# A change to a kernel

A Trainium2 kernel in raw Bass. Each change is traced through the code before it is run; then its result is given, and at the end why.

## The inputs

From the reference program:

~~~python
kernel_name = 'mk_adaln_d1_jaxref_r4_f33fa8'
_drawn_inputs = setup_inputs
def setup_inputs(seed: int=0):
    np.random.seed(seed)
    _w = jnp.asarray
    def _L0_attn_setup():
        import jax, jax.numpy as jnp
        import numpy as np
        B, T, C, H = (4, 1024, 512, 16)
        Dh = C // H
        def _feature_map(x):
            return jax.nn.elu(x) + 1.0
        key = jax.random.key(seed)
        ks = jax.random.split(key, 7)
        s = 0.02
        return {'x': jax.random.normal(ks[0], (B, T, C), dtype=jnp.float32), 'cos': jax.random.uniform(ks[1], (T, Dh), dtype=jnp.float32), 'sin': jax.random.uniform(ks[2], (T, Dh), dtype=jnp.float32), 'Wq': jax.random.normal(ks[3], (C, C), dtype=jnp.float32) * s, 'Wk': jax.random.normal(ks[4], (C, C), dtype=jnp.float32) * s, 'Wv': jax.random.normal(ks[5], (C, C), dtype=jnp.float32) * s, 'Wo': jax.random.normal(ks[6], (C, C), dtype=jnp.float32) * s}
    _L0_attn_in = _L0_attn_setup()
    def _L0_ffn_setup():
        import jax, jax.numpy as jnp
        import numpy as np
        IN_F, OUT_F = (512, 512)
        N_EXPERTS, RANK, TOP_K = (8, 128, 2)
        key = jax.random.key(seed)
        k_x, k_r, k_a, k_b = jax.random.split(key, 4)
        hidden_states = jax.random.normal(k_x, (4, 1024, IN_F), dtype=jnp.float32)
        router_w = jax.random.normal(k_r, (IN_F, N_EXPERTS), dtype=jnp.float32) * IN_F ** (-0.5)
        Wa = jax.random.normal(k_a, (N_EXPERTS, IN_F, RANK), dtype=jnp.float32) * IN_F ** (-0.5)
        Wb = jax.random.normal(k_b, (N_EXPERTS, RANK, OUT_F), dtype=jnp.float32) * RANK ** (-0.5)
        return {'hidden_states': hidden_states, 'router_w': router_w, 'Wa': Wa, 'Wb': Wb}
    _L0_ffn_in = _L0_ffn_setup()
    _L0_c = _w((lambda *s: np.random.randn(*s).astype(np.float32) * 0.05)(2, 512))
    _L0_wmod = _w((lambda *s: np.random.randn(*s).astype(np.float32) * 0.05)(512, 6 * 512) * 512 ** (-0.5))
    _d = {'L0_attn_x': _L0_attn_in['x'], 'L0_attn_cos': _L0_attn_in['cos'], 'L0_attn_sin': _L0_attn_in['sin'], 'L0_attn_Wq': _L0_attn_in['Wq'], 'L0_attn_Wk': _L0_attn_in['Wk'], 'L0_attn_Wv': _L0_attn_in['Wv'], 'L0_attn_Wo': _L0_attn_in['Wo'], 'L0_ffn_router_w': _L0_ffn_in['router_w'], 'L0_ffn_Wa': _L0_ffn_in['Wa'], 'L0_ffn_Wb': _L0_ffn_in['Wb'], 'L0_c': _L0_c, 'L0_wmod': _L0_wmod}
    _x0 = _d['L0_attn_x']
    _d['L0_attn_x'] = jax.random.normal(jax.random.fold_in(jax.random.key(seed), 1), (2, 1024, 512), dtype=_x0.dtype)
    del _x0
    return _d
def setup_inputs(seed=0):
    import zlib
    import numpy as np
    out = dict(_drawn_inputs(seed))
    spreads = {}
    factors = {'L0_attn_Wq': 8.0, 'L0_attn_Wk': 8.0, 'L0_attn_Wv': 6.904, 'L0_attn_Wo': 7.57}
    for name, (base, spread) in spreads.items():
        noise = np.random.default_rng([zlib.crc32(name.encode()), seed]).standard_normal(out[name].shape)
        drawn = base * np.exp(spread * noise) if base else spread * noise
        out[name] = jnp.asarray(drawn.astype(out[name].dtype))
    for name, factor in factors.items():
        out[name] = (out[name] * factor).astype(out[name].dtype)
    return out
~~~

## The kernel

This version passes the check below. Parts that the changes do not touch are left out, as marked.

~~~python
from contextlib import ExitStack
import concourse.bass as bass
from concourse import mybir
ALU = mybir.AluOpType
ACT = mybir.ActivationFunctionType
AX = mybir.AxisListType
F32 = mybir.dt.float32
F32R = mybir.dt.float32r
U32 = mybir.dt.uint32
P = 128
LN_EPS = 1e-5
DEN_EPS = 1e-6
# ... lines 13 to 15 left out
CA, SA, SB, CB, GA, GB = range(6)
IN_WMOD = [1, 0, 3, 4, 2, 5]
Q, K, V = range(3)
def adaln_block(nc, x, c_cols, wq, wk, wv, wo, router, wa, wb, wmod, out):
    TOK, C = x.shape
    B = c_cols.shape[2]
    E, R, _ = wb.shape
    KC = C // P
    NT = TOK // P
    TB = NT // B
    DH = 32
    H = C // DH
    NB = E * R // C
# ... lines 29 to 35 left out
    ROW = C * 4
    WQKV_AT = BASE
    WO_AT = WQKV_AT + 2 * 3 * KC * ROW
    XQ_AT = WO_AT + KC * ROW
    U_AT = XQ_AT + NT * ROW
    WA_AT = U_AT + 2 * B * KC * ROW
    MODS_AT = WA_AT + 2 * KC * NB * ROW
    STAGE_AT = MODS_AT + 6 * B * ROW
    SMALL_AT = STAGE_AT + 13 * ROW
    def at(name, shape, dt, offset):
        return nc.alloc_sbuf_tensor_at(name, shape, dt, offset=offset)
    w_hi = at("w_hi", [P, 3, KC, C], F32R, WQKV_AT)
    w_lo = at("w_lo", [P, 3, KC, C], F32R, WQKV_AT + 3 * KC * ROW)
    ROWLEN = C + 2
    G = 2
    TG = NT // G
    CAP = TG * P
    BLOCKS = 2 * TG + E - 1
# ... lines 54 to 60 stand in the diff
        block_end[0] += -(-n * width * 4 // 32) * 32
        return t
    x_blk = block_row("x_blk", XBLK, ROWLEN)
    wa_blk = block_row("wa_blk", WBLK, KC * R)
# ... lines 65 to 74 stand in the diff
    m_hi = at("m_hi", [P, B, KC, C], F32R, U_AT)
    m_lo = at("m_lo", [P, B, KC, C], F32R, U_AT + B * KC * ROW)
    wa_f = at("wa_f", [P, KC, E * R], F32, WA_AT + KC * NB * ROW)
    ROWS = 3
    rows = at("rows", [P, ROWS, 2, ROWLEN], F32, WA_AT)
    h2T = at("h2T", [P, C], F32, WA_AT + 2 * ROWS * ROWLEN * 4 + 16)
    wmod_raw = at("wmod_raw", [P, 6, KC, C], F32, U_AT)
    raw = at("w_raw", [P, 3, KC, C], F32, WQKV_AT + 3 * KC * ROW)
    mods = at("mods", [P, 6, B, C], F32, MODS_AT)
    def stage(name, n, dt=F32, rows=1, shape=None):
        return at(name, shape or [P, rows * C], dt, STAGE_AT + n * ROW)
# ... lines 86 to 107 left out
    def small(name, shape, dt=F32):
        n = 1
        for d in shape[1:]:
            n *= d
        t = at(name, shape, dt, small_end[0])
        small_end[0] += -(-n * 4 // 32) * 32
        return t
# ... lines 115 to 147 left out
    counting = small("counting", [P, 32], U32)
# ... lines 149 to 151 left out
    base_u = small("base_u", [P, G * E], U32)
    base_row = small("base_row", [P, G, E])
    cum_init = small("cum_init", [P, G, E])
    token_no = small("token_no", [P, 2, NT], U32)
    own = small("own", [P, 2, E])
    own_sum = small("own_sum", [P, E])
    cum = small("cum", [P, E])
    picked = small("picked", [P, 2, E])
    slot = small("slot", [P, 2, 2], U32)
    slot_f = small("slot_f", [P, 2])
    ex_count = small("ex_count", [P, E])
    ex_blocks = small("ex_blocks", [P, E])
    ex_end = small("ex_end", [P, E])
    blk_expert_f = small("blk_expert_f", [P, BLOCKS])
# ... lines 166 to 169 left out
    blk_expert = small("blk_expert", [P, NBLK], U32)
    blk_row = small("blk_row", [P, NBLK], U32)
    blk_mask = small("blk_mask", [P, NBLK], U32)
    blk_to = small("blk_to", [P, NBLK], U32)
    slots = nc.dram_tensor("slots", [G * E * CAP, ROWLEN], F32, kind="Internal").ap()
    wa_by = nc.dram_tensor("wa_by", [E * P, KC * R], F32, kind="Internal").ap()
    parts = nc.dram_tensor("parts", [2 * TOK, C], F32, kind="Internal").ap()
    parts_t = parts.rearrange("(n p) c -> p n c", p=P)
    with ExitStack() as ctx:
# ... lines 179 to 187 left out
        def sem(name):
            return ctx.enter_context(nc.semaphore(name))
        c_in, wo_in, router_in, wa_in, wb_in = (sem(s) for s in ("c_in", "wo_in", "router_in", "wa_in", "wb_in"))
# ... lines 191 to 200 left out
        gate_step, gates_ready, wo_gated = sem("gate_step"), sem("gates_ready"), sem("wo_gated")
# ... lines 202 to 213 left out
        attn_mm, x1_ready = sem("attn_mm"), sem("x1_ready")
# ... lines 215 to 217 left out
            sem(s) for s in ("logit_mm", "logits_ready", "top2_step", "gap_ready", "ratio_ready"))
        own_ready, pos_mm, picked_ready, slot_ready, cum_ready = (
# ... lines 220 to 226 stand in the diff
        blk_in = [sem(f"blk_in{n}") for n in range(XBLK)]
        blk_out = [sem(f"blk_out{n}") for n in range(YBLK)]
        wa_copied = sem("wa_copied")
# ... lines 230 to 236 stand in the diff
        sp_passed, pool_passed, dve_passed, act_passed, pe_passed = (
            sem(s) for s in ("sp_passed", "pool_passed", "dve_passed", "act_passed", "pe_passed"))
# ... lines 239 to 251 left out
        TABLE = 15
# ... lines 253 to 259 stand in the diff
            for r, s in enumerate(sems):
# ... lines 261 to 266 stand in the diff
        block = ctx.enter_context(nc.Block())
        @block.sync
        def _(sp):
            def load_wmod(n):
                j = IN_WMOD[n]
                return sp.dma_start(wmod_raw[:, n, :, :], chunked(wmod[:, cols(j, C)]))
            def load_wo(b):
                return sp.dma_start(wo_f[:], chunked(wo)).then_inc(wo_in, 16)
            sp.dma_start(c_sb[:], c_cols).then_inc(c_in, 16)
            for n, arrived in ((CA, ca_in), (SA, sa_in)):
                for g in range(2):
                    k = slice(g * KC // 2, (g + 1) * KC // 2)
                    sp.dma_start(wmod_raw[:, n, k, :], chunked(wmod[:, cols(IN_WMOD[n], C)])[:, k, :]).then_inc(arrived[g], 16)
            sp.dma_start(xq[:, 0, :], x_t[:, 0, :]).then_inc(x_in[0], 16)
            for j, w in ((K, wk), (V, wv), (Q, wq)):
                sp.dma_start(raw[:, j, :, :], chunked(w)).then_inc(w_in[j], 16)
                if j == V:
                    sp.dma_start(xq[:, 1, :], x_t[:, 1, :]).then_inc(x_in[1], 16)
            load_wmod(SB).then_inc(sb_in, 16)
            sp.dma_start(xq[:, 2:TB, :], x_t[:, 2:TB, :]).then_inc(x_in[2], 16)
            for n in (CB, GA, GB):
                load_wmod(n).then_inc(wmod_in, 16)
            load_wo(0)
# ... lines 290 to 303 stand in the diff
                sp.wait_ge(qz_ready, n + 1)
                wait(sp, x1_ready, n - 1)
                sp.dma_start(xq[:, n, :], x_t[:, n, :]).then_inc(x_again[n % 2], 16)
            def store(n):
                sp.wait_ge(out_ready, n + 1)
                sp.dma_start(out_t[:, n, :], xq[:, n, :]).then_inc(out_done, 16)
            def load_block(s):
                if s % BLOCKS == 0:
                    g = s // BLOCKS
                    sp.wait_ge(tables_ready, g + 1)
                    in_all(sp, scattered, TG * (g + 1), 32)
                if s >= XBLK:
                    sp.wait_ge(xT_mm, s - XBLK + 1)
                    sp.wait_ge(to_ready, s - XBLK + 1)
                    sp.wait_ge(y_ready, s - XBLK + 1)
                first = sp.value_load(blk_row[0:1, s:s + 1], min_val=0, max_val=G * E * CAP - P)
                sp.dma_start(x_blk[:, s % XBLK, :], slots[bass.ds(first, P), :]).then_inc(blk_in[s % XBLK], 16)
            def load_wa(s):
                if s == 0:
                    sp.wait_ge(wa_sorted, 16 * KC)
                if s >= WBLK:
                    sp.wait_ge(up_mm, s - WBLK + 1)
                e = sp.value_load(blk_expert[0:1, s:s + 1], min_val=0, max_val=E - 1)
                sp.dma_start(wa_blk[:, s % WBLK, :], wa_by[bass.ds(e * P, P), :]).then_inc(wa_blk_in[s % WBLK], 16)
            def load_ahead(s):
# ... lines 329 to 334 left out
                if (s + 3) // BLOCKS == g:
# ... lines 336 to 348 stand in the diff
            sp.dma_start(wb_f[:].rearrange("p (e c) -> p e c", c=C), wb.rearrange("e r c -> r e c")).then_inc(wb_in, 16)
            for i in range(TB - 1, NT + 1):
                a, b, c = SLOT_BATCHES.get(i, NO_SLOTS)
                if a is not None:
                    load_ahead(a)
                if i + 1 < NT:
                    reload_x(i + 1)
# ... lines 356 to 373 stand in the diff
        @block.gpsimd
        def _(pool):
            nc.gpsimd.memset(ident[:], 1.0).then_inc(const_step, 1)
            pool.wait_ge(const_step, 1)
            nc.gpsimd.affine_select(out=ident[:], in_=ident[:], compare_op=ALU.is_equal, fill=0.0, base=0,
# ... lines 379 to 381 left out
            def routing_constants():
                nc.gpsimd.affine_select(out=before_it[:], in_=ones[:], compare_op=ALU.is_gt, fill=0.0, base=0,
                                        pattern=[[1, P]], channel_multiplier=-1).then_inc(route_consts, 1)
                nc.gpsimd.iota(counting[:], pattern=[[1, 32]], base=0, channel_multiplier=0).then_inc(route_step, 1)
                nc.gpsimd.iota(base_u[:], pattern=[[CAP, G * E]], base=0, channel_multiplier=0).then_inc(route_step, 1)
# ... lines 387 to 395 left out
                nc.gpsimd.tensor_scalar(steps_128[:], count_f[:, 0:E], float(P), None, ALU.mult).then_inc(route_consts, 1)
# ... lines 397 to 400 left out
            def inverse_std(m):
                pool.wait_ge(stats_ready, m + 1)
                wait_apart(pool, pool_passed, h_ready, m)
                nc.gpsimd.tensor_scalar(var_eps[:], mean_var[:, 1:2], LN_EPS, None, ALU.add).then_inc(var_ready, 1)
                pool.wait_ge(var_ready, m + 1)
                nc.gpsimd.tensor_tensor(rstd[:], var_eps[:], minus_half[:], ALU.pow).then_inc(rstd_ready, 1)
            def inverse_std_2(n):
                pool.wait_ge(stats2_ready, n + 1)
                wait(pool, h2_ready, n)
                nc.gpsimd.tensor_scalar(var_eps_2[:], mean_var_2[:, 1:2], LN_EPS, None, ALU.add).then_inc(var2_ready, 1)
# ... lines 411 to 413 left out
            def add_k(i, first):
# ... lines 415 to 417 left out
                    nc.gpsimd.tensor_copy(k_acc[:], k_sb[:]).then_inc(k_added, 1)
# ... lines 419 to 429 stand in the diff
                                        ALU.subtract).then_inc(mod_lo_ready, 1)
            for b in range(B):
                i = b * TB
                inverse_std(i + 1)
                if b == 0:
# ... lines 435 to 438 left out
                    with pool.Fori(2, GA + 1) as t:
# ... lines 440 to 443 left out
                    inverse_std(GA + 2)
                    for t in (GA, GA + 1):
# ... lines 446 to 448 left out
                    routing_constants()
# ... lines 450 to 457 stand in the diff
                wait_apart(pool, pool_passed, logits_ready, n)
                nc.gpsimd.tensor_scalar(sq_floor[:], sq_sum[:], NORM_FLOOR * NORM_FLOOR, None, ALU.max).then_inc(sq_floored, 1)
# ... lines 460 to 467 stand in the diff
                    if k == 1:
                        pool.wait_ge(row_copied, n + 1)
                    nc.gpsimd.indirect_dma_start(
                        out=slots[:, :], out_offset=bass.IndirectOffsetOnAxis(ap=slot[:, n % 2, k:k + 1], axis=0),
                        in_=rows[:, n % ROWS, k, :], in_offset=None).then_inc(scattered[n % ROWS], 16)
            def scatter_block(s):
                pool.wait_ge(y_ready, s + 1)
                pool.wait_ge(to_ready, s + 1)
                nc.gpsimd.indirect_dma_start(
                    out=parts[:, :], out_offset=bass.IndirectOffsetOnAxis(ap=blk_to[:, s:s + 1], axis=0),
# ... lines 478 to 486 stand in the diff
            def step(i):
                a, b, c = SLOT_BATCHES.get(i, NO_SLOTS)
                t = i + TB + 1
# ... lines 490 to 498 stand in the diff
                    if s is not None:
# ... lines 500 to 506 stand in the diff
            for i in range(NT + 1):
                step(i)
# ... lines 509 to 517 stand in the diff
            act.wait_ge(c_in, 16)
# ... lines 519 to 522 left out
            def spread_mod(u, bank, n, b):
                wait_apart(act, act_passed, mod_mm, u + 1)
                nc.scalar.activation(mods[:, n, b, :], bank[:], ACT.Identity,
                                     bias=mod_bias[:, bass.ds(n, 1)]).then_inc(mod_ready, 1)
# ... lines 527 to 562 left out
            def tile(i, row=None, k_done=False, d=None):
# ... lines 564 to 568 left out
                if d is not None:
# ... lines 570 to 572 left out
                if d is not None:
                    split_mod(d, 0)
                if d is not None:
                    split_mod(d + 1, 1)
                phi_parts_q(i)
            def sum_k_out(b):
# ... lines 579 to 584 stand in the diff
                    nc.scalar.activation(m_hi[:, b, j, :], m_ps[b][j][:], ACT.Copy).then_inc(m_hi_ready, 1)
# ... lines 586 to 588 left out
            act.wait_ge(wmod_in, 16 * 3)
# ... lines 590 to 595 stand in the diff
            phi_parts_k(TB)
            split_m(0)
            def split_qz(n):
                act.wait_ge(qz_transposed, n + 1)
                wait(act, attn_mm, n)
                nc.scalar.activation(qzT_hi[:], t_ps[:], ACT.Copy).then_inc(qzT_hi_ready, 1)
# ... lines 602 to 605 left out
            def square_sum(n):
                act.wait_ge(h2_ready, n + 1)
                wait(act, norm_ready, n)
                if n >= ROWS:
                    act.wait_ge(scattered[n % ROWS], 32 * (n // ROWS))
                nc.scalar.activation(rows[:, n % ROWS, 1, 0:C], rows[:, n % ROWS, 0, 0:C], ACT.Square, accum_out=sq_sum[:]).then_inc(sq_ready, 1)
            def copy_row(n):
                act.wait_ge(sq_ready, n + 1)
                nc.scalar.activation(rows[:, n % ROWS, 1, 0:C], rows[:, n % ROWS, 0, 0:C], ACT.Copy).then_inc(row_copied, 1)
# ... lines 615 to 625 left out
            def weigh_y(s):
# ... lines 627 to 629 left out
                if s >= YBLK:
# ... lines 631 to 636 stand in the diff
                if (s + 1) % BLOCKS:
# ... lines 638 to 641 left out
            def step(i):
# ... lines 643 to 646 left out
                if t < NT:
# ... lines 648 to 657 stand in the diff
                    split_m(1)
                if b is not None:
# ... lines 660 to 670 left out
                if c is not None:
# ... lines 672 to 674 left out
            split_qz(0)
            phi_parts_q(TB)
            for i in range(NT + 1):
                step(i)
# ... lines 679 to 687 stand in the diff
            dve.wait_ge(const_ready, 1)
# ... lines 689 to 701 left out
            nc.vector.tensor_scalar(exp_c[:], exp_c[:], 1.0, None, ALU.add).then_inc(silu_step, 1)
# ... lines 703 to 705 left out
            nc.vector.tensor_tensor(silu_c[:], exp_c[:], c_sb[:], ALU.mult).then_inc(silu_ready, 1)
            dve.wait_ge(silu_ready, 1)
            nc.vector.tensor_tensor(silu_wide[:], ones[:].unsqueeze(1).broadcast_to((P, KC, P)),
                                    silu_c[:, :, 1].unsqueeze(2).broadcast_to((P, KC, P)), ALU.mult).then_inc(silu_wide_ready, 1)
# ... lines 710 to 782 left out
            def phi_k(i):
# ... lines 784 to 786 left out
                nc.vector.scalar_tensor_tensor(out=k_sb[:], in0=exp_k[:], scalar=1.0, in1=relu_k[:],
                                               op0=ALU.min, op1=ALU.add).then_inc(k_ready, 1)
            def phi_q(i):
                dve.wait_ge(q_parts, i + 1)
                nc.vector.scalar_tensor_tensor(out=xq[:, i, :], in0=exp_q[:], scalar=1.0, in1=relu_q[:],
                                               op0=ALU.min, op1=ALU.add).then_inc(q_ready, 1)
            def tile(i, b, d=None, row=None, gates=None):
                next_norm(i + 1, b)
                if gates is not None:
                    dve.wait_ge(mod_ready, B * (gates + GA + 1))
                    floor_gate(B * gates, gates + GA, 0)
                phi_k(i)
                if row is not None:
                    mod_sums(d, row, range(B))
                if gates is not None:
# ... lines 802 to 807 stand in the diff
                nc.vector.tensor_tensor(kv_sb[:].rearrange("p (j e) -> p j e", e=P),
                                        kv_ps[:].rearrange("p (j e) -> p j e", e=P),
                                        head_mask[:].unsqueeze(1).broadcast_to((P, KC, P)),
                                        ALU.mult).then_inc(kv_ready, 1)
# ... lines 812 to 824 left out
                tile(t, 0, B * t, t + 1)
# ... lines 826 to 831 stand in the diff
            rest_of_m(0)
            phi_k(TB)
            def normalise_q(n):
                ksum = mods[:, CA, n // TB, :]
                wait(dve, q_ksum_ready, n)
                nc.vector.tensor_tensor(q_ksum[:], xq[:, n, :], ksum, ALU.mult).then_inc(q_ksum_ready, 1)
                dve.wait_ge(q_ksum_ready, n + 1)
                nc.vector.tensor_reduce(den[:], q_ksum[:].rearrange("p (h d) -> p h d", d=DH), AX.X,
                                        ALU.add).then_inc(den_step, 1)
                dve.wait_ge(den_step, 3 * n + 1)
                nc.vector.tensor_scalar(den_eps[:], den[:], DEN_EPS, None, ALU.add).then_inc(den_step, 1)
# ... lines 843 to 846 left out
                nc.vector.tensor_tensor(qz[:].rearrange("p (h d) -> p h d", d=DH),
                                        xq[:, n, :].rearrange("p (h d) -> p h d", d=DH),
                                        z[:].unsqueeze(2).broadcast_to((P, H, DH)), ALU.mult).then_inc(qz_ready, 1)
# ... lines 850 to 852 left out
            def add_attention(n):
                dve.wait_ge(attn_mm, n + 1)
                dve.wait_ge(x_again[n % 2], rounds(n, 2))
                nc.vector.tensor_tensor(xq[:, n, :], xq[:, n, :], attn_ps[:], ALU.add).then_inc(x1_ready, 1)
                dve.wait_ge(x1_ready, n + 1)
            def modulate_2(n):
                b = n // TB
                if n >= ROWS:
                    dve.wait_ge(scattered[n % ROWS], 32 * (n // ROWS))
                nc.vector.scalar_tensor_tensor(out=rows[:, n % ROWS, 0, 0:C], in0=xq[:, n, :], scalar=mean_var_2[:, 0:1],
                                               in1=mods[:, CB, b, :], op0=ALU.subtract, op1=ALU.mult).then_inc(h2_scaled, 1)
# ... lines 864 to 867 left out
            def choose(n):
# ... lines 869 to 871 left out
                nc.vector.tensor_scalar(logits[:], logit_ps, inv_norm[:, 0:1], None, ALU.mult).then_inc(logits_ready, 1)
# ... lines 873 to 880 left out
                nc.vector.tensor_tensor(own[:], expert_no[:].unsqueeze(1).broadcast_to((P, 2, E)),
                                        top_at_f[:].unsqueeze(2).broadcast_to((P, 2, E)), ALU.is_equal).then_inc(own_ready, 1)
                dve.wait_ge(own_ready, 2 * n + 1)
                nc.vector.tensor_tensor(own_sum[:], own[:, 0, :], own[:, 1, :], ALU.add).then_inc(own_ready, 1)
            def end_rows(n):
                dve.wait_ge(ratio_ready, n + 1)
                nc.vector.tensor_scalar(ratio_1[:], ratio[:], 1.0, None, ALU.add).then_inc(weight_step, 1)
                nc.vector.tensor_copy(rows[:, n % ROWS, :, C:C + 1].bitcast(U32), token_no[:, :, n:n + 1])
                dve.wait_ge(weight_step, 2 * n + 1)
                nc.vector.reciprocal(rows[:, n % ROWS, 0, C + 1:C + 2], ratio_1[:]).then_inc(weight_step, 1)
                dve.wait_ge(weight_step, 2 * n + 2)
                nc.vector.tensor_tensor(rows[:, n % ROWS, 1, C + 1:C + 2], ratio[:], rows[:, n % ROWS, 0, C + 1:C + 2],
                                        ALU.mult).then_inc(row_ends_ready, 1)
            def find_slots(n):
                g = n // TG
                dve.wait_ge(pos_mm, n + 1)
                nc.vector.tensor_tensor(picked[:], own[:], pos_ps.unsqueeze(1).broadcast_to((P, 2, E)),
                                        ALU.mult).then_inc(picked_ready, 1)
                nc.vector.tensor_tensor(cum[:], cum[:], own_sum[:], ALU.add).then_inc(cum_ready, 1)
                dve.wait_ge(picked_ready, n + 1)
                nc.vector.tensor_reduce(slot_f[:], picked[:], AX.X, ALU.add).then_inc(slot_summed, 1)
                dve.wait_ge(slot_summed, n + 1)
                nc.vector.tensor_copy(slot[:, n % 2, :], slot_f[:]).then_inc(slot_ready, 1)
            def make_tables(g):
                here = slice(g * BLOCKS, (g + 1) * BLOCKS)
                first = TABLE * g
                blocks = (P, BLOCKS, E)
                dve.wait_ge(total_mm, g + 1)
                nc.vector.tensor_tensor(ex_count[:], total_ps, base_row[:, g, :], ALU.subtract).then_inc(table_step, 1)
                if g + 1 < G:
                    nc.vector.tensor_copy(cum[:], cum_init[:, g + 1, :]).then_inc(cum_ready, 1)
                dve.wait_ge(table_step, first + 1)
                nc.vector.tensor_tensor(ex_more[:], ex_count[:].unsqueeze(2).broadcast_to((P, E, E)),
                                        steps_128[:].unsqueeze(1).broadcast_to((P, E, E)), ALU.is_gt).then_inc(table_step, 1)
                dve.wait_ge(table_step, first + 2)
                nc.vector.tensor_reduce(ex_blocks[:], ex_more[:], AX.X, ALU.add).then_inc(table_step, 1)
                dve.wait_ge(table_step, first + 3)
                nc.vector.tensor_tensor_scan(ex_end[:], ones[:, 0:E], ex_blocks[:], 0.0, ALU.mult, ALU.add).then_inc(table_step, 1)
                dve.wait_ge(table_step, first + 4)
                nc.vector.tensor_tensor(ex_le[:], ex_end[:].unsqueeze(1).broadcast_to(blocks),
                                        count_f[:, 0:BLOCKS].unsqueeze(2).broadcast_to(blocks), ALU.is_le).then_inc(table_step, 1)
                dve.wait_ge(table_step, first + 5)
                nc.vector.tensor_reduce(blk_expert_f[:], ex_le[:], AX.X, ALU.add).then_inc(table_step, 1)
                nc.vector.tensor_tensor(ex_start[:], ex_end[:].unsqueeze(1).broadcast_to(blocks), ex_le[:],
                                        ALU.mult).then_inc(table_step, 1)
                dve.wait_ge(table_step, first + 7)
                nc.vector.tensor_reduce(blk_first[:], ex_start[:], AX.X, ALU.max).then_inc(table_step, 1)
                nc.vector.tensor_tensor(ex_own[:], blk_expert_f[:].unsqueeze(2).broadcast_to(blocks),
                                        expert_no[:].unsqueeze(1).broadcast_to(blocks), ALU.is_equal).then_inc(table_step, 1)
                dve.wait_ge(table_step, first + 9)
                nc.vector.tensor_tensor(blk_off[:], count_f[:, 0:BLOCKS], blk_first[:], ALU.subtract).then_inc(table_step, 1)
                nc.vector.tensor_tensor(ex_own[:], ex_own[:], ex_count[:].unsqueeze(1).broadcast_to(blocks),
                                        ALU.mult).then_inc(table_step, 1)
                nc.vector.tensor_scalar(blk_expert_f[:], blk_expert_f[:], float(E - 1), None, ALU.min).then_inc(table_step, 1)
                dve.wait_ge(table_step, first + 12)
                nc.vector.tensor_scalar(blk_off[:], blk_off[:], float(P), float(CAP - P), ALU.mult, ALU.min).then_inc(table_step, 1)
                nc.vector.tensor_reduce(blk_left[:], ex_own[:], AX.X, ALU.add).then_inc(table_step, 1)
                nc.vector.tensor_copy(blk_expert[:, here], blk_expert_f[:])
                dve.wait_ge(table_step, first + 14)
                nc.vector.scalar_tensor_tensor(out=blk_row_f[:], in0=blk_expert_f[:], scalar=float(CAP), in1=blk_off[:],
                                               op0=ALU.mult, op1=ALU.add).then_inc(table_step, 1)
                nc.vector.tensor_tensor(blk_left[:], blk_left[:], blk_off[:], ALU.subtract).then_inc(tables_left, 1)
                dve.wait_ge(table_step, first + TABLE)
                dve.wait_ge(tables_left, g + 1)
                nc.vector.tensor_scalar(blk_mask[:, here], blk_left[:], row_no[:, 0:1], None, ALU.is_gt)
                nc.vector.tensor_scalar(blk_row[:, here], blk_row_f[:], float(g * E * CAP), None, ALU.add).then_inc(tables_ready, 1)
            def find_rows_to(s):
                dve.wait_ge(blk_in[s % XBLK], rounds(s, XBLK))
                dve.wait_ge(tables_ready, s // BLOCKS + 1)
                nc.vector.copy_predicated(blk_to[:, s:s + 1], blk_mask[:, s:s + 1],
                                          x_blk[:, s % XBLK, C:C + 1].bitcast(U32)).then_inc(to_ready, 1)
            def copy_wa(s):
                if s >= WBLK:
                    dve.wait_ge(up_mm, s - WBLK + 1)
                dve.wait_ge(tables_ready, s // BLOCKS + 1)
                e = dve.value_load(blk_expert[0:1, s:s + 1], min_val=0, max_val=E - 1)
                nc.vector.tensor_copy(wa_blk[:, s % WBLK, :].rearrange("p (k r) -> p k r", r=R),
                                      wa_f[:, :, bass.ds(e * R, R)]).then_inc(wa_copied, 1)
            def gate_y(s):
                dve.wait_ge(y_mm, s + 1)
                dve.wait_ge(blk_out[s % YBLK], 16 * (s // YBLK))
                nc.vector.scalar_tensor_tensor(out=y_blk[:, s % YBLK, :], in0=y_ps[:],
                                               scalar=x_blk[:, s % XBLK, C + 1:C + 2], in1=mods[:, GB, 1, :],
# ... lines 964 to 980 stand in the diff
                if i >= 1:
# ... lines 982 to 984 left out
                if t + 1 < NT:
                    statistics(t + 1, xq[:, t + 1, :])
# ... lines 987 to 992 stand in the diff
                    find_rows_to(a)
                if t < NT:
                    phi_k(t)
                if t + 1 < NT:
                    modulate(t + 1, xq[:, t + 1, :], mods[:, CA, 1, :], mods[:, SA, 1, :])
# ... lines 998 to 1000 left out
                if b is not None:
                    find_rows_to(b)
                if i + 1 < NT:
# ... lines 1004 to 1020 stand in the diff
            rest_of_hT(TB + 1)
# ... lines 1022 to 1027 left out
            for j in range(BLOCKS):
                find_rows_to(BLOCKS + j)
                if j + 2 < BLOCKS:
# ... lines 1031 to 1040 stand in the diff
        def _(pe):
            mm = nc.tensor.matmul
# ... lines 1043 to 1159 left out
            def transpose_qz(n):
                pe.wait_ge(qz_ready, n + 1)
                wait(pe, qzT_lo_ready, n)
                wait(pe, h2T_ready, n - 1)
                if n == 0:
                    pe.wait_ge(m_ready, KC)
                for k in range(KC):
                    last = nc.tensor.transpose(t_ps[:, cols(k)], qz[:, cols(k)], ident[:])
                last.then_inc(qz_transposed, 1)
# ... lines 1169 to 1190 left out
            def positions(n):
                pe.wait_ge(own_ready, 2 * n + 2)
                if n + n // TG:
                    pe.wait_ge(cum_ready, n + n // TG)
                mm(pos_ps, before_it[:], own_sum[:], start=True, stop=False)
                mm(pos_ps, ones[:], cum[:], start=False, stop=True).then_inc(pos_mm, 1)
            def totals(g):
                pe.wait_ge(cum_ready, TG * (g + 1) + g)
                pe.wait_ge(picked_ready, TG * (g + 1))
                mm(total_ps, ones[:], cum[:], start=True, stop=True).then_inc(total_mm, 1)
# ... lines 1201 to 1219 left out
            def block_down(s, e):
# ... lines 1221 to 1224 left out
                mm(y_ps[:], upT_blk[:, s % 2, :], wb_f[:, bass.ds(e * C, C)], start=True, stop=True).then_inc(y_mm, 1)
# ... lines 1226 to 1236 left out
            def step(i):
                a, b, c = SLOT_BATCHES.get(i, NO_SLOTS)
                t = i + TB + 1
                if t < NT:
# ... lines 1241 to 1254 stand in the diff
                        transpose_h(t + 1)
                    times_q(t)
                if i == TB - 1:
                    make_m(1)
                if b is not None:
                    block_slot(b)
                if i < NT:
# ... lines 1262 to 1269 stand in the diff
                    route(i)
# ... lines 1271 to 1313 left out
~~~

## The check

Each version is built for the chip and then run in the instruction-level simulator with its race detector on. The run must end, and the outputs must be finite and agree with the reference within bounds. A version can fail by a data race, a semaphore race, a deadlock, NaN or inf, wrong values, a read of memory that it has not written, or a refusal by the build. The simulator fills memory that was never written with NaN and refuses most reads of bytes that still belong to an earlier tile. The race detector takes semaphore waits and drains, with what follows from them, as order. Queue order serves between TensorE's matmuls and transposes, except in the row-tile case below; on another engine it does not order a compute instruction's write after an earlier compute instruction's read, whatever the distance. It also counts as data races, when nothing orders them, two engines on one PSUM bank and 32-partition quadrant, reads included; two matmuls from different row tiles of one tiling mode into one bank and quadrant; and two Pool instructions in which different Q7 cores both read or both write the same 16 partitions, the cores being counted from each operand's start partition. A wait on an engine's compute instruction covers its earlier compute instructions. Most reads of SBUF or PSUM bytes last written under another tensor's name are refused, padding included.

## Change 1, to the kernel above

~~~diff
--- before.py
+++ after.py
@@ -54,7 +54,7 @@
     NBLK = G * BLOCKS
     wb_f = at("wb_f", [P, E * C], F32, WQKV_AT)
     BLOCK_AT = WQKV_AT + E * ROW
-    XBLK, WBLK, YBLK, PARTS = 5, 3, 3, 3
+    XBLK, WBLK, YBLK = 5, 3, 3
     block_end = [BLOCK_AT]
     def block_row(name, n, width, dt=F32):
         t = at(name, [P, n, width], dt, block_end[0])
@@ -65,10 +65,8 @@
     xT_blk = block_row("xT_blk", 2, C)
     upT_blk = block_row("upT_blk", 2, P)
     y_blk = block_row("y_blk", YBLK, C)
-    part_0 = block_row("part_0", PARTS, C)
-    part_1 = block_row("part_1", PARTS, C)
-    last_0 = at("last_0", [P, TG, C], F32, U_AT)
-    last_1 = at("last_1", [P, TG, C], F32, U_AT + TG * ROW)
+    part_0 = at("part_0", [P, TG, C], F32, U_AT)
+    part_1 = at("part_1", [P, TG, C], F32, U_AT + TG * ROW)
     assert block_end[0] <= XQ_AT
     wo_f = at("wo_f", [P, KC, C], F32, WO_AT)
     xq = at("xq", [P, NT, C], F32, XQ_AT)
@@ -220,7 +218,7 @@
             sem(s) for s in ("own_ready", "pos_mm", "picked_ready", "slot_ready", "cum_ready"))
         slot_summed = sem("slot_summed")
         weight_step, row_ends_ready, row_copied = sem("weight_step"), sem("row_ends_ready"), sem("row_copied")
-        filled = sem("filled")
+        filled = [sem(f"filled{g}") for g in range(G)]
         scattered = [sem(f"scattered{n}") for n in range(ROWS)]
         route_step, route_consts = sem("route_step"), sem("route_consts")
         total_mm, table_step, tables_left, tables_ready = (sem(s) for s in ("total_mm", "table_step", "tables_left", "tables_ready"))
@@ -230,7 +228,7 @@
         wa_sorted, wa_blk_in = sem("wa_sorted"), [sem(f"wa_blk_in{n}") for n in range(WBLK)]
         xT_mm, xT_ready, up_mm, up_ready = (sem(s) for s in ("xT_mm", "xT_ready", "up_mm", "up_ready"))
         y_mm, y_ready, to_ready = (sem(s) for s in ("y_mm", "y_ready", "to_ready"))
-        part_in = [sem(f"part_in{n}") for n in range(PARTS)]
+        part_in = [sem(f"part_in{n}") for n in range(TG)]
         last_in = [[sem(f"last_in{n}_{half}") for half in range(2)] for n in range(TG // 2)]
         half_added = sem("half_added")
         parts_added, parts_gated, out_ready = sem("parts_added"), sem("parts_gated"), sem("out_ready")
@@ -253,7 +251,7 @@
         SLOT_BATCHES = {9: (None, 0, 1), 10: (2, 3, 4), 11: (5, 6, 7), 12: (8, 9, 10), 13: (11, 12, 13), 14: (14, 15, 16),
                         15: (17, 18, 19), 16: (20, 21, 22)}
         NO_SLOTS = (None, None, None)
-        PARTS_FROM = 6
+        PARTS_FROM = 4
         def rounds(s, n):
             return 16 * (s // n + 1)
         def in_all(eng, sems, upto, each=16):
@@ -261,6 +259,9 @@
                 n = len(range(r, upto, len(sems)))
                 if n:
                     eng.wait_ge(s, each * n)
+        def part_of(j, lag):
+            t = (j - PARTS_FROM - lag) // 2
+            return t if (j - PARTS_FROM - lag) % 2 == 0 and 0 <= t < TG else None
         def load_last(eng, n, half, dst):
             t = half * NT + TG + 2 * n
             eng.dma_start(dst[:, 2 * n:2 * n + 2, :], parts_t[:, t:t + 2, :]).then_inc(last_in[n][half], 16)
@@ -290,14 +291,10 @@
             sp.dma_start(router_raw[:], router).then_inc(router_in, 16)
             sp.dma_start(wa_f[:], chunked(wa)).then_inc(wa_in, 16)
             sp.dma_start(xq[:, TB:NT, :], x_t[:, TB:NT, :]).then_inc(x_in[3], 16)
-            FILL = 4
             sp.wait_ge(wa_in, 16)
             for k in range(KC):
                 sp.dma_start(wa_by.rearrange("(e p) (k r) -> p e k r", p=P, r=R)[:, :, k, :],
                              wa_f[:, k, :].rearrange("p (e r) -> p e r", r=R)).then_inc(wa_sorted, 16)
-            sp.dma_start(slots.rearrange("(p m r) c -> p m (r c)", p=P, r=FILL),
-                         wa_f[:].rearrange("p k n -> p (k n)")[:, 0:FILL * ROWLEN].unsqueeze(1).broadcast_to(
-                             (P, G * E * CAP // P // FILL, FILL * ROWLEN))).then_inc(filled, 16)
             sp.wait_ge(m_mm, KC)
             load_wo(1)
             def reload_x(n):
@@ -336,13 +333,6 @@
                     load_block(s + 3)
                 if g == 0 and (s + 2) // BLOCKS == g:
                     load_wa(s + 2)
-            def load_parts(n):
-                if n == 0:
-                    in_all(sp, blk_out, BLOCKS)
-                if n >= PARTS:
-                    sp.wait_ge(out_ready, n - PARTS + 1)
-                for half, dst in ((0, part_0), (1, part_1)):
-                    sp.dma_start(dst[:, n % PARTS, :], parts_t[:, half * NT + n, :]).then_inc(part_in[n % PARTS], 16)
             for n in range(TB):
                 reload_x(n)
             sp.wait_ge(q_mm, NT)
@@ -356,18 +346,18 @@
                 for s in (b, c):
                     if s is not None:
                         load_ahead(s)
+            stored = 0
             for j in range(BLOCKS):
                 load_ahead(BLOCKS + j)
-                t = (j - PARTS_FROM) // 2
-                if j >= PARTS_FROM and j % 2 == 0 and t < TG:
-                    load_parts(t)
-                    if t >= 2:
-                        store(t - 2)
-            for t in range(TG - 2, TG):
-                store(t)
+                if part_of(j, 7) is not None:
+                    store(stored)
+                    stored += 1
+            for n in range(stored, TG):
+                store(n)
+            sp.wait_ge(out_ready, TG)
             in_all(sp, blk_out, NBLK)
             for n in range(TG // 2):
-                load_last(sp, n, 0, last_0)
+                load_last(sp, n, 0, part_0)
             for n in range(TG, NT):
                 store(n)
             sp.wait_ge(out_done, 16 * NT)
@@ -419,11 +409,6 @@
                 else:
                     pool.wait_ge(k_added, i)
                     nc.gpsimd.tensor_tensor(k_acc[:], k_acc[:], k_sb[:], ALU.add).then_inc(k_added, 1)
-            def gate_wo(b):
-                pool.wait_ge(wo_in, 16 * (b + 1))
-                pool.wait_ge(gates_ready, 2)
-                nc.gpsimd.tensor_tensor(wo_f[:], wo_f[:], mods[:, GA, b, :].unsqueeze(1).broadcast_to((P, KC, C)),
-                                        ALU.mult).then_inc(wo_gated, 1)
             def rest_of_mod(d, b):
                 pool.wait_ge(mod_hi_ready, d + 1 - B)
                 nc.gpsimd.tensor_tensor(mod_acc_lo[b][:], mod_acc[b][:], f32(mod_acc_hi[b][:]),
@@ -450,8 +435,6 @@
                 else:
                     for t in (TB - 2, TB - 1):
                         inverse_std(t + 1)
-                        if t == TB - 2:
-                            gate_wo(b)
                         add_k(t, False)
             def inverse_norm(n):
                 pool.wait_ge(sq_ready, n + 1)
@@ -460,8 +443,8 @@
                 pool.wait_ge(sq_floored, n + 1)
                 nc.gpsimd.tensor_tensor(inv_norm[:], sq_floor[:], minus_half[:], ALU.pow).then_inc(norm_ready, 1)
             def scatter_rows(n):
-                if n == 0:
-                    pool.wait_ge(filled, 16)
+                if n % TG == 0:
+                    pool.wait_ge(filled[n // TG], 16)
                 pool.wait_ge(slot_ready, n + 1)
                 pool.wait_ge(row_ends_ready, n + 1)
                 for k in range(2):
@@ -478,9 +461,8 @@
                     in_=y_blk[:, s % YBLK, :], in_offset=None, bounds_check=2 * TOK - 1,
                     oob_is_err=False).then_inc(blk_out[s % YBLK], 16)
             def add_parts(n):
-                pool.wait_ge(part_in[n % PARTS], 32 * (n // PARTS + 1))
-                nc.gpsimd.tensor_tensor(part_0[:, n % PARTS, :], part_0[:, n % PARTS, :], part_1[:, n % PARTS, :],
-                                        ALU.add).then_inc(parts_added, 1)
+                pool.wait_ge(part_in[n], 32)
+                nc.gpsimd.tensor_tensor(part_0[:, n, :], part_0[:, n, :], part_1[:, n, :], ALU.add).then_inc(parts_added, 1)
             def block_slot(s):
                 if s % BLOCKS:
                     scatter_block(s - 1)
@@ -490,9 +472,9 @@
                 if t < NT:
                     if t + 1 < NT:
                         inverse_std(t + 1)
-                    if t == NT - 2:
-                        gate_wo(1)
                     add_k(t, False)
+                if i and i % TG == 0:
+                    scatter_rows(i - 1)
                 if i < NT:
                     inverse_std_2(i)
                 for s in (a, b):
@@ -500,7 +482,7 @@
                         block_slot(s)
                 if i < NT:
                     inverse_norm(i)
-                if i >= 1:
+                if i >= 1 and i % TG:
                     scatter_rows(i - 1)
                 if c is not None:
                     block_slot(c)
@@ -509,9 +491,8 @@
             scatter_block(BLOCKS - 1)
             for j in range(BLOCKS):
                 block_slot(BLOCKS + j)
-                t = (j - PARTS_FROM) // 2 - 1
-                if j >= PARTS_FROM and j % 2 == 0 and 0 <= t < TG:
-                    add_parts(t)
+                if part_of(j, 3) is not None:
+                    add_parts(part_of(j, 3))
             scatter_block(NBLK - 1)
         @block.scalar
         def _(act):
@@ -579,6 +560,11 @@
                 act.wait_ge(ksum_mm, b + 1)
                 act.wait_ge(h_ready, (b + 1) * TB)
                 nc.scalar.activation(mods[:, CA, b, :], ksum_ps[b][:], ACT.Copy).then_inc(ksum_ready, 1)
+            def fill_slots(g):
+                fill = 4
+                act.dma_start(slots[g * E * CAP:(g + 1) * E * CAP, :].rearrange("(p m r) c -> p m (r c)", p=P, r=fill),
+                              wa_f[:].rearrange("p k n -> p (k n)")[:, 0:fill * ROWLEN].unsqueeze(1).broadcast_to(
+                                  (P, E * CAP // P // fill, fill * ROWLEN))).then_inc(filled[g], 16)
             def split_m(b):
                 for j in range(KC):
                     act.wait_ge(m_mm, b * KC + j + 1)
@@ -590,6 +576,9 @@
             with act.Fori(2, 5) as t:
                 tile(t, t, d=B * t)
             tile(GA + 1, GA + 1)
+            act.wait_ge(wa_in, 16)
+            for g in range(G):
+                fill_slots(g)
             for i in (TB - 2, TB - 1):
                 tile(i)
             sum_k_out(0)
@@ -631,6 +620,12 @@
                     act.wait_ge(blk_out[s % YBLK], 16 * (s // YBLK))
                 nc.scalar.activation(y_blk[:, s % YBLK, :], y_ps[:], ACT.Copy,
                                      scale=x_blk[:, s % XBLK, C + 1:C + 2]).then_inc(y_ready, 1)
+            def load_parts(n):
+                if n == 0:
+                    in_all(act, blk_out, BLOCKS)
+                    act.wait_ge(x1_ready, NT)
+                for half, dst in ((0, part_0), (1, part_1)):
+                    act.dma_start(dst[:, n, :], parts_t[:, half * NT + n, :]).then_inc(part_in[n], 16)
             def block_slot(s):
                 if s % BLOCKS == 0:
                     copy_xT(s)
@@ -648,10 +643,10 @@
                     phi_parts_k(t)
                 if t == NT - 1:
                     sum_k_out(1)
+                if i + 1 < NT:
+                    split_qz(i + 1)
                 if a is not None:
                     block_slot(a)
-                if i + 1 < NT:
-                    split_qz(i + 1)
                 if t < NT:
                     copy_v(t)
                 if i == TB - 1:
@@ -679,9 +674,12 @@
             weigh_y(BLOCKS - 1)
             for j in range(BLOCKS):
                 block_slot(BLOCKS + j)
+                if part_of(j, 0) is not None:
+                    load_parts(part_of(j, 0))
             in_all(act, blk_out, NBLK)
+            act.wait_ge(out_ready, TG)
             for n in range(TG // 2):
-                load_last(act, n, 1, last_1)
+                load_last(act, n, 1, part_1)
         @block.vector
         def _(dve):
             nc.vector.memset(head_mask[:], 0.0).then_inc(const_ready, 1)
@@ -802,6 +800,11 @@
                     floor_gate(B * gates + 1, gates + GA, 1)
                 rest_of_hT(i + 1)
                 phi_q(i)
+            def gate_wo(b):
+                dve.wait_ge(wo_in, 16 * (b + 1))
+                dve.wait_ge(gates_ready, 2)
+                nc.vector.tensor_tensor(wo_f[:], wo_f[:], mods[:, GA, b, :].unsqueeze(1).broadcast_to((P, KC, C)),
+                                        ALU.mult).then_inc(wo_gated, 1)
             def mask_kv(b):
                 dve.wait_ge(kv_mm, (b + 1) * TB)
                 wait(dve, m_mm, b * KC)
@@ -826,6 +829,7 @@
             for g in range(2):
                 tile(TB - 3 + g, 0, gates=g)
             dve.wait_ge(x_in[3], 16)
+            gate_wo(0)
             tile(TB - 1, 1)
             mask_kv(0)
             next_norm(TB + 1, 1)
@@ -964,17 +968,17 @@
                                                op0=ALU.mult, op1=ALU.mult).then_inc(y_ready, 1)
             def finish(n):
                 dve.wait_ge(parts_added, n + 1)
-                nc.vector.tensor_tensor(part_0[:, n % PARTS, :], part_0[:, n % PARTS, :], mods[:, GB, n // TB, :],
+                nc.vector.tensor_tensor(part_0[:, n, :], part_0[:, n, :], mods[:, GB, n // TB, :],
                                         ALU.mult).then_inc(parts_gated, 1)
                 dve.wait_ge(parts_gated, n + 1)
-                nc.vector.tensor_tensor(xq[:, n, :], xq[:, n, :], part_0[:, n % PARTS, :], ALU.add).then_inc(out_ready, 1)
+                nc.vector.tensor_tensor(xq[:, n, :], xq[:, n, :], part_0[:, n, :], ALU.add).then_inc(out_ready, 1)
             def finish_last(n):
                 t = n - TG
                 dve.wait_ge(last_in[t // 2][0], 16)
-                nc.vector.tensor_tensor(xq[:, n, :], xq[:, n, :], last_0[:, t, :], ALU.add).then_inc(half_added, 1)
+                nc.vector.tensor_tensor(xq[:, n, :], xq[:, n, :], part_0[:, t, :], ALU.add).then_inc(half_added, 1)
                 dve.wait_ge(last_in[t // 2][1], 16)
                 dve.wait_ge(half_added, t + 1)
-                nc.vector.tensor_tensor(xq[:, n, :], xq[:, n, :], last_1[:, t, :], ALU.add).then_inc(out_ready, 1)
+                nc.vector.tensor_tensor(xq[:, n, :], xq[:, n, :], part_1[:, t, :], ALU.add).then_inc(out_ready, 1)
             def step(i):
                 a, b, c = SLOT_BATCHES.get(i, NO_SLOTS)
                 t = i + TB + 1
@@ -987,6 +991,10 @@
                 if i + 1 == TB:
                     mask_kv(1)
                     dve.wait_ge(ksum_ready, B)
+                if i and i % TG == 0:
+                    end_rows(i - 1)
+                    find_slots(i - 1)
+                    make_tables(i // TG - 1)
                 if i + 1 < NT:
                     normalise_q(i + 1)
                 if a is not None:
@@ -1004,17 +1012,17 @@
                     rest_of_qz(i + 1)
                 if i < NT:
                     modulate_2(i)
-                if i >= 1:
+                if i >= 1 and i % TG:
                     end_rows(i - 1)
                     find_slots(i - 1)
+                if t == NT - 2:
+                    gate_wo(1)
                 if i == TB - 1:
                     rest_of_m(1)
                 if t + 1 < NT:
                     rest_of_hT(t + 1)
                 if c is not None:
                     find_rows_to(c)
-                if i and i % TG == 0:
-                    make_tables(i // TG - 1)
             dve.wait_ge(ksum_ready, 1)
             dve.wait_ge(wo_gated, 1)
             normalise_q(0)
@@ -1031,10 +1039,10 @@
                     copy_wa(BLOCKS + j + 2)
                 if j:
                     gate_y(BLOCKS + j - 1)
-                t = (j - PARTS_FROM) // 2 - 1
-                if j >= PARTS_FROM and j % 2 == 0 and 0 <= t < TG:
-                    finish(t)
+                if part_of(j, 5) is not None:
+                    finish(part_of(j, 5))
             gate_y(NBLK - 1)
+            finish(TG - 1)
             for n in range(TG, NT):
                 finish_last(n)
         @block.tensor
@@ -1241,14 +1249,21 @@
                     times_k(t)
                 if t == NT - 1:
                     sum_k(1)
-                if i >= 1:
+                early = t < NT or i % TG == 0
+                if i >= 1 and early:
                     positions(i - 1)
                 if i < NT:
                     attention(i)
+                if i >= 1 and not early:
+                    positions(i - 1)
+                if i and i < NT and i % TG == 0:
+                    totals(i // TG - 1)
+                if i + 1 < NT:
+                    transpose_qz(i + 1)
                 if a is not None:
                     block_slot(a)
-                if i + 1 < NT:
-                    transpose_qz(i + 1)
+                if i == NT:
+                    totals(i // TG - 1)
                 if t < NT:
                     times_v(t)
                     if t + 1 < NT:
@@ -1262,8 +1277,6 @@
                     transpose_h2(i)
                 if t < NT:
                     add_kv(t, t - TB)
-                if i and i % TG == 0:
-                    totals(i // TG - 1)
                 if c is not None:
                     block_slot(c)
                 if i < NT:
~~~

### Trace

1. The hunks in order.
- `PARTS` is removed; `part_0`/`part_1` leave the block rows and become [P, TG, C] at `U_AT` and `U_AT + TG*ROW`, replacing `last_0`/`last_1`.
- `filled` becomes G semaphores, and `part_in` goes from 3 to TG.
- `PARTS_FROM` is 4, and `part_of(j, lag)` is new.
- SP loses the fill of `slots` and `load_parts`; stores use lag 7, and the last loads wait `out_ready` TG.
- Pool loses `gate_wo`, `scatter_rows` waits `filled[n // TG]` and runs early at i = 8 and 16, and `add_parts` has lag 3.
- ACT gains `fill_slots` and `load_parts`, and `split_qz` goes before `block_slot(a)`.
- DVE gains `gate_wo`, `end_rows`/`find_slots`/`make_tables` run early at i = 8 and 16, and `finish` has lag 5.
- PE moves `positions`, `totals` and `transpose_qz`.

2. Space and shapes. TOK = 2048, C = 512, P = 128, so KC = 4, NT = 16, B = 2, TB = TG = 8, E = 8, CAP = 1024, BLOCKS = 23, NBLK = 46 and ROW = 2048 bytes. U spans 16 rows; `part_0` covers rows 0 to 7 (`m_hi`) and `part_1` rows 8 to 15 (`m_lo`). The block area shrinks. SBUF holds.

3. Is M still being read when parts arrive? The first `load_parts(0)` has `act.wait_ge(x1_ready, NT)`. `x1_ready` 16 comes from `add_attention(15)`, which waited `attn_mm` 16, hence every attention matmul. DVE's own work on `m_lo` precedes that. Closed.

4. The fill. `E * CAP // P // fill` is 8192/128/4 = 16, and 128·16·4 = 8192 rows, so each group is fully covered. The source is 4·514 = 2056 floats of the 4096 in `wa_f`. `wa_f` starts at WA_AT + 16384; `rows` ends at WA_AT + 12336 and `h2T` at WA_AT + 14400, so neither overwrites it. `wmod_raw` ends where `wa_f` starts. ACT waits `wa_in` 16 before reading, and SP issues that load with no wait ahead of it, so no cycle forms. ACT and SP may both issue such a copy under HWDGE.

5. Can a block load see an unfilled row? Pool waits `filled[0]` before scatter 0 and `filled[1]` before scatter 8. SP's `load_block` at s = 0 and 23 waits `in_all(sp, scattered, TG * (g + 1), 32)`, which follows those scatters. For g = 0 this is 96, 96 and 64; scatter 8 cannot add to `scattered[2]` early, since `modulate_2(8)` waits 64 there. Closed for data and semaphores.

6. `gate_wo(0)` on DVE. `gates_ready` 2 comes before it, because both gate tiles ran. `wo_in` 16 is a free DMA. `gate_wo(1)` at t = 14, i = 5, waits `wo_in` 32, which follows `m_mm` 4; PE's first M comes before the step loop. That wait also puts the overwrite behind the first M's reads. PE needs the second gate at i = 7. Operands are fp32 SBUF.

7. Did `wo_gated` also order Pool for DVE? `dve.wait_ge(wo_gated, 1)` before `normalise_q(0)` now covers only DVE. The `inverse_std` results that DVE needs for tiles 8 and 9 follow Pool's modulation work, so order against that work plausibly remains. The deciding lines of `next_norm` and the stage layout are left out.

8. Step i = 8. PE: `positions(7)` waits `own_ready` 16 and `cum_ready` 7, then come attention(8) and `totals(0)` with `cum_ready` 8 and `picked_ready` 8. DVE: `find_slots(7)` waits `pos_mm` 8, raises both, and `make_tables(0)` waits `total_mm` 1. Then `normalise_q(9)` frees `transpose_qz(9)` and `split_qz(9)`. `end_rows(7)` needs `ratio_ready` 8; ACT's ratio call is in left-out lines, and only the hidden lines at the head of its step leave room for it before `split_qz`. No printed cycle.

9. Does early `find_slots(7)` overwrite `slot[:, 1, :]` while scatter 5 reads it? Formerly `modulate_2(8)` waited `scattered[2]` 64, which covers scatter 5; that wait now comes later. Another chain: Pool issues scatter 5 in step 6, `inverse_norm(7)` follows in step 7, and its `norm_ready` has to reach `choose(7)`, which uses `inv_norm`. That orders the index read if it ends with the Pool instruction. Full DMA completion was not ordered for n = 15 in the earlier version either: its last such wait covered scatter 12, not 13. That version passed with the same pattern, so the index read counts as done by then. This is indirect but consistent.

10. The small PSUM results. `total_ps` is written after `picked_ready` 8, so DVE has finished `pos_ps`. DVE reads the total before `modulate_2(8)`, which feeds the next routing matmul. `cum` is reset after `total_mm`; `positions(8)` waits `cum_ready` 9. At steps 9 to 15 `positions` follows attention, while DVE needs `find_slots` only later. Closed.

11. Step 16. PE runs `positions(15)`, then `block_slot(20)`, then `totals(1)`, while DVE sits in `make_tables(1)`. Slot 20 was loaded with `to_ready` 16, reached earlier. Pool's `scatter_rows(15)` needs `slot_ready` 16, raised before the tables. Slot 20's compute uses ACT and an SP-loaded `wa_blk`. PE reaches `totals(1)`.

12. Group 1 tail. Loads: j = 4, 6, …, 18 give 0 to 7. Adds: j = 7, 9, …, 21 give 0 to 7. Finishes: j = 9, …, 21 give 0 to 6, and `finish(TG - 1)` gives 7. Stores: j = 11, …, 21 give 0 to 5, then 6 and 7. ACT at j = 4 waits block scatters 0 to 22; Pool issues scatter 22 before its loop. DVE j = 9 needs Pool j = 7, which needs `y_ready` 30 from DVE j = 7. SP's store at j = 11 needs DVE j = 9, whose block was loaded at SP j = 6. No cycle.

13. Semaphores and reuse there. Each `part_in[n]` gets exactly 32. The `blk_out` counts 128, 128 and 112 cannot be met by later scatters, as each `y_blk` reuse waits the older one. The last loads into `part_0` and `part_1` wait `out_ready` 8, behind every finish and so every Pool add. The bytes carry the same names throughout.

14. Left open. The change adds 6 semaphores against the 256 on the core, of which some are reserved; left-out declarations prevent a total. The addresses of `ex_le`, `ex_own` and the transpose banks of the blocks are left out as well, so the reordering there stays a residual risk.

15. Weighing. No printed line yields a fault. The riskiest new access is the early write of `slot` at n = 7, closed by `norm_ready` behind Pool's scatter 5; next is the load over M, closed by `act.wait_ge(x1_ready, NT)`. The forecast is a pass, with risk in hidden aliasing and waits.

Verdict before the run: it passes the check (chance of passing: 71 in 100).

### Result

The version failed with a data race.

~~~text
RaceCondition: Single-core race (core 0)
WRITE(slot_141) without proper synchronization with prior op READ(slot_141) that updates scattered2 to 48, but this WRITE only waited on scattered2 >= 32.
Prior Instruction I-1714 :  PL DMACopy out=[dt.float32@slots_set:[[514, 16384], [1, 514]]] in=[dt.float32@rows_64_set+2056:[[3084, 128], [1, 514]], dt.uint32@slot_141_set+2:[[4, 128], [1, 1]], R[Pool_last_index_1712]] queue=qPoolDynamic mode=Copy oob_is_err=True cce_op=AluOpType.bypass single_packet=False ant_dge_precooked=False  update:S[scattered2]+=16
Current Instruction I-3953 : DVE TensorCopy wait:S[slot_summed]>=8 out=[dt.uint32@slot_141_set+2:[[4, 128], [1, 2]]] in=[dt.float32@slot_f_142_set:[[2, 128], [1, 2]]]  update:S[slot_ready]++1
~~~

## Trying a fix

The message pairs DVE's `slot` write in `find_slots(7)` (`slot_summed` 8) with the first scatter of row tile 5: rows offset 2056 is index 2, slot offset 2 is parity 1, and it raises `scattered2` from 32 to 48. DVE had waited only 32, in `modulate_2(5)`. Formerly `modulate_2(8)`, waiting 64, preceded `find_slots(7)`; the change's early `find_slots(i - 1)` at i = 8 runs ahead of it. Step 9 of the trace took `norm_ready` as closing this, but that Pool instruction does not show that an earlier DMA has finished reading its indices. With `slot` kept at two parities, the repair must supply the completion of scatter n - 2. A wait at the write serves every n and keeps the early order, including n = 15, where `modulate_2(15)` covers scatter 12 but not 13.

~~~diff
--- before.py
+++ after.py
@@ -905,4 +905,6 @@
                 nc.vector.tensor_reduce(slot_f[:], picked[:], AX.X, ALU.add).then_inc(slot_summed, 1)
                 dve.wait_ge(slot_summed, n + 1)
+                if n >= 2:
+                    dve.wait_ge(scattered[(n - 2) % ROWS], 32 * ((n - 2) // ROWS + 1))
                 nc.vector.tensor_copy(slot[:, n % 2, :], slot_f[:]).then_inc(slot_ready, 1)
             def make_tables(g):
~~~

For n = 7 the wait is `scattered[2]` at 64, both scatters of tile 5; for n = 15 it is `scattered[1]` at 160. Pool issues those in steps 6 and 14, so no cycle forms. The next increments on the same semaphore, from tile n + 1, follow this wait through `slot_ready`. No space or semaphore is added. The remaining risk is a second fault hidden behind this one, in the moved tables, the left-out aliases or the tail. Chance of passing: 72 in 100.

The patched version passed the check.

The pass confirms that waiting for scatter n - 2 closes the reported pair, in the simulator and not on a chip. The patch cures the fault: the early order, the tables and the moved loads all stay. `find_slots(7)` gives up only its overlap with scatter 5's completion. In steps where `modulate_2(n + 1)` still comes first, the wait repeats its count. Whether n = 15 needed it was not tested alone.

## Why change 1 failed

The deciding rule is that the race detector holds the offsets in use until a DMA completion count that covers their read; here that is the count of the scatter itself. Before the change, for n from 2 to 14, the wait in `modulate_2(n + 1)` covered scatter n - 2, the previous user of the same parity of `slot`, before `find_slots(n)` in the same step.

Harm on a chip is unclear. The Trainium skill's DMA page puts descriptor generation on Q7 cores, and a later Pool instruction, `inverse_norm(7)`, had likely finished before this write; the waits of `choose(7)` that would show it are left out.

The trace in hindsight. Step 9 found the exact pair and the lost wait, then closed it with "if it ends with the Pool instruction". The printed `.then_inc(scattered[n % ROWS], 16)` is the DMA's completion signal, and between `modulate_2(5)` and the early `find_slots(7)` no printed DVE line waits for `scattered[2]`. The patched version adds that wait at the write.

The step also leaned on n = 15 in the passing kernel. Its count is right, but "so the index read counts as done by then" does not follow. By step 15 ACT waits through `blk_out` for block scatters issued after scatter 13, and such a later full count likely ordered scatter 13's read. At i = 8 no block scatter exists. Step 15 repeated the false closure.

To carry over. When a change moves a write ahead of other waits in the same step, recompute for each rotating buffer which DMA completion count still covers the last reader. To the race detector, a later compute instruction of the engine that issued an indirect DMA does not by itself show that its offsets are free.
